# A change to a kernel

A Trainium2 kernel in Tile for eight cores. Each change is traced through the code before it is run; then its result is given, and at the end why.

## The inputs

From the reference program:

~~~python
kernel_name = 'mk_vit_tower_postln_d1_tok_img768_r4_d61e68'
~~~

The reference program's inputs, by name, type and shape, before any split over the cores:

~~~text
x: bfloat16 [64, 224, 224, 3]
L0_tok_W: bfloat16 [192, 768]
L0_tok_b: bfloat16 [192]
L0_tok_cls_token: bfloat16 [1, 1, 192]
L0_tok_pos_embed: bfloat16 [1, 197, 192]
L0_attn_w_in: bfloat16 [768, 192]
L0_attn_w_conv: bfloat16 [384, 1, 4]
L0_attn_w_xproj: bfloat16 [33, 384]
L0_attn_w_dt: bfloat16 [384, 1]
L0_attn_b_dt: bfloat16 [384]
L0_attn_a_log: bfloat16 [384, 16]
L0_attn_d_param: bfloat16 [384]
L0_attn_w_out: bfloat16 [192, 384]
L0_ffn_W_qkv: bfloat16 [576, 192]
L0_ffn_b_qkv: bfloat16 [576]
L0_ffn_W_gate: bfloat16 [8, 192]
L0_ffn_b_gate: bfloat16 [8]
L0_ffn_A: bfloat16 [8, 16, 192]
L0_ffn_B_lora: bfloat16 [8, 576, 16]
L0_ffn_W_proj: bfloat16 [192, 192]
L0_ffn_b_proj: bfloat16 [192]
~~~

## The kernel

This version passes the check below. Parts that the changes do not touch are left out, as marked.

~~~python
from concourse import mybir
BF = mybir.dt.bfloat16
F32 = mybir.dt.float32
F16 = mybir.dt.float16
F32R = mybir.dt.float32r
AL = mybir.AluOpType
AF = mybir.ActivationFunctionType
AX = mybir.AxisListType
NIMG = 8
T = 197
TP = 198
KA, KB = 116, 82
SHIFT = 24.0
QS = (0, 98)
KW = (98, 99)
def input_shard_spec():
    return {"x": (("core_a", "core_b", "hbm"), None, None, None)}
def kernel(tc, ins, outs):
    nc = tc.nc
    out = outs[0]
    mm, tr = nc.tensor.matmul, nc.tensor.transpose
    V, S, G = nc.vector, nc.scalar, nc.gpsimd
    from contextlib import ExitStack
    with ExitStack() as st:
        cp = st.enter_context(tc.sbuf_pool(name="cp", bufs=1))
        wk = st.enter_context(tc.sbuf_pool(name="wk", bufs=2))
        w4 = st.enter_context(tc.sbuf_pool(name="w4", bufs=4))
        pu = st.enter_context(tc.psum_pool(name="pu", bufs=2))
        py = st.enter_context(tc.psum_pool(name="py", bufs=1))
# ... lines 30 to 32 left out
        def psf(p, n):
            t = pm.tile([128, 512], F32, name="mm", tag="mm")
            return t[:p, :n]
        def psb(p, n):
            t = pm.tile([128, 1024], BF, name="mb", tag="mm")
            return t[:p, :n]
        def psh(p, n):
            t = pm.tile([128, 1024], F16, name="mh", tag="mm")
            return t[:p, :n]
        x = ins["x"]
        xts = {}
        def load_x(b):
            for h in range(2):
                t = wk.tile([98, 768], BF, name="xt", tag="xt", bufs=4)
                src = x[b, h * 112:(h + 1) * 112, :, :].rearrange("(i r) (j w) c -> i j r (w c)", r=16, w=16)
                for i in range(7):
                    nc.sync.dma_start(out=t[i * 14:(i + 1) * 14, :].rearrange("p (r q) -> p r q", r=16), in_=src[i])
                xts[b, h] = t
        wtok = ld.tile([96, 2, 768], BF, name="wtok")
        nc.sync.dma_start(out=wtok[:], in_=ins["L0_tok_W"].rearrange("(m p) k -> p m k", p=96))
        load_x(0)
        pos = ld.tile([99, 2, 192], BF, name="pos")
        for h in range(2):
            nc.gpsimd.dma_start(out=pos[:, h, :], in_=ins["L0_tok_pos_embed"][0, QS[h]:QS[h] + 99, :])
        tokb = ld.tile([96, 2], BF, name="tokb")
        nc.gpsimd.dma_start(out=tokb[:], in_=ins["L0_tok_b"].rearrange("(m p) -> p m", p=96))
        clsT = ld.tile([96, 2], BF, name="clsT")
        nc.gpsimd.dma_start(out=clsT[:], in_=ins["L0_tok_cls_token"][0, 0, :].rearrange("(m p) -> p m", p=96))
        win = ld.tile([128, 6, 192], BF, name="win")
        nc.sync.dma_start(out=win[:], in_=ins["L0_attn_w_in"].rearrange("(j p) k -> p j k", p=128))
        wcv = ld.tile([128, 3, 4], BF, name="wcv")
        nc.sync.dma_start(out=wcv[:], in_=ins["L0_attn_w_conv"].rearrange("(j p) o k -> p j (o k)", p=128))
        wxp = ld.tile([33, 384], BF, name="wxp")
        nc.sync.dma_start(out=wxp[:], in_=ins["L0_attn_w_xproj"][:, :])
        wdtb = ld.tile([128, 3], BF, name="wdtb")
        nc.sync.dma_start(out=wdtb[:], in_=ins["L0_attn_w_dt"].rearrange("(j p) o -> p (j o)", p=128))
        bdt = cp.tile([128, 3], BF, name="bdt")
        nc.sync.dma_start(out=bdt[:], in_=ins["L0_attn_b_dt"].rearrange("(j p) -> p j", p=128))
        alog = ld.tile([128, 3, 16], BF, name="alog")
        nc.sync.dma_start(out=alog[:], in_=ins["L0_attn_a_log"].rearrange("(j p) n -> p j n", p=128))
        dpar = ld.tile([128, 3], BF, name="dpar")
        nc.sync.dma_start(out=dpar[:], in_=ins["L0_attn_d_param"].rearrange("(j p) -> p j", p=128))
        load_x(1)
        wout = ld.tile([96, 2, 384], BF, name="wout")
        nc.sync.dma_start(out=wout[:], in_=ins["L0_attn_w_out"].rearrange("(m p) k -> p m k", p=96))
        wqkv = ld.tile([96, 6, 192], BF, name="wqkv")
        nc.sync.dma_start(out=wqkv[:], in_=ins["L0_ffn_W_qkv"].rearrange("(m p) k -> p m k", p=96))
        wg = ld.tile([8, 192], BF, name="wg")
        nc.sync.dma_start(out=wg[:], in_=ins["L0_ffn_W_gate"][:, :])
        la = ld.tile([128, 192], BF, name="la")
        nc.sync.dma_start(out=la[:], in_=ins["L0_ffn_A"].rearrange("n r d -> (n r) d"))
        lb = ld.tile([96, 6, 8, 16], BF, name="lb")
        for j in range(6):
            nc.sync.dma_start(out=lb[:, j], in_=ins["L0_ffn_B_lora"][:, j * 96:(j + 1) * 96, :].rearrange("n p r -> p n r"))
        wpj = ld.tile([96, 2, 192], BF, name="wpj")
        nc.sync.dma_start(out=wpj[:], in_=ins["L0_ffn_W_proj"].rearrange("(m p) k -> p m k", p=96))
        ones = ld.tile([128, 128], BF, name="ones")
        V.memset(ones[:], 1.0)
        ident = cp.tile([128, 128], BF, name="ident")
        G.affine_select(out=ident[:], in_=ones[:], pattern=[[-1, 128]], compare_op=AL.is_equal, fill=0.0, base=0, channel_multiplier=1)
        identf = cp.tile([128, 128], F32, name="identf")
        V.tensor_copy(identf[:], ident[:])
        identh = cp.tile([128, 128], F16, name="identh")
        V.tensor_copy(identh[:], ident[:])
        identr = cp.tile([128, 128], F32R, name="identr")
        V.tensor_copy(identr[:], ident[:])
        identc = cp.tile([128, 96], BF, name="identc")
        V.memset(identc[96:128], 0.0)
        V.tensor_copy(identc[:96], ident[:96, :96])
        mhalf = cp.tile([128, 2], F32, name="mhalf")
        V.memset(mhalf[:], -0.5)
        sht = cp.tile([128, 1], F32, name="sht")
        V.memset(sht[:], -SHIFT)
        wtr = ld.tile([96, 2, 768], BF, name="wtr")
# ... lines 107 to 109 left out
        wtT = cp.tile([128, 6, 192], BF, name="wtT")
# ... lines 111 to 117 left out
        posT = cp.tile([96, 2, T], F32, name="posT")
        ps = psb(96, 400).rearrange("p (m t) -> p m t", m=2)
# ... lines 120 to 122 left out
        tokbf = cp.tile([96, 2], F32, name="tokbf")
# ... lines 124 to 127 left out
        wcvf = ld.tile([128, 3, 4], F32, name="wcvf")
        V.tensor_copy(wcvf[:], wcv[:])
        dgC = cp.tile([128, 3, 4, 128], F32R, name="dgC")
# ... lines 131 to 133 left out
        wiT = cp.tile([128, 2, 768], BF, name="wiT")
# ... lines 135 to 141 left out
        wdt = cp.tile([128, 3], F32, name="wdt")
        V.tensor_copy(wdt[:], wdtb[:])
        onesh = cp.tile([33, 128], F16, name="onesh")
        V.memset(onesh[:], 1.0)
        wxf = cp.tile([128, 3, 80], F32R, name="wxf")
        V.tensor_scalar(wxf[:], ones[:, 0:80].unsqueeze(1).to_broadcast([128, 3, 80]), 0.0, None, op0=AL.mult)
        ps = psb(128, 108).rearrange("p (j k) -> p j k", j=3)
# ... lines 149 to 153 left out
        amat = cp.tile([128, 3, 16], F32, name="amat")
        S.activation(amat[:], alog[:], AF.Exp)
        V.tensor_scalar(amat[:], amat[:], -1.0, None, op0=AL.mult)
        dparf = cp.tile([128, 3], F32, name="dparf")
        V.tensor_copy(dparf[:], dpar[:])
        dgD = cp.tile([128, 3, 128], F32R, name="dgD")
        for j in range(3):
            V.tensor_scalar(dgD[:, j, :], ident[:], dparf[:, j:j + 1], None, op0=AL.mult)
        xT = [cp.tile([128, 6, 2, T], BF, name=f"xT{p}") for p in range(1)]
        ab = [cp.tile([128, 2, 4, TP], F32, name=f"ab{p}") for p in range(3)]
        h1T = [cp.tile([128, 2, T], F16, name=f"h1T{p}") for p in range(3)]
# ... lines 165 to 171 left out
        hhs = [cp.tile([128, 2, 2, TP], BF, name=f"hh{p}") for p in range(3)]
        hls = [cp.tile([128, 2, 2, TP], BF, name=f"hl{p}") for p in range(3)]
# ... lines 174 to 176 left out
        x0r = [cp.tile([128, 2, 4 + TP], F32R, name=f"x0r{p}") for p in range(2)]
        for t in x0r:
            V.tensor_scalar(t[:, :, 0:4], ones[:, 0:8].rearrange("p (a b) -> p a b", a=2), 0.0, None, op0=AL.mult)
        Mp = [[cp.tile([128, 16, k], F16, name=f"M{p}{k}") for k in (KA, KB)] for p in range(4)]
        dTp = [cp.tile([128, 4, 384], F16, name=f"dT{p}") for p in range(2)]
# ... lines 182 to 186 left out
        W = {}
        def late_setup():
            woT = cp.tile([128, 3, 192], F32R, name="woT")
# ... lines 190 to 196 left out
            wq = cp.tile([128, 2, 2, 12, 32], BF, name="wq")
            wv = cp.tile([128, 2, 12, 17], BF, name="wv")
# ... lines 199 to 201 left out
            blq = cp.tile([128, 2, 12, 32], BF, name="blq")
            blv = cp.tile([128, 12, 17], BF, name="blv")
# ... lines 204 to 228 left out
            wga = cp.tile([128, 2, 136], BF, name="wga")
# ... lines 230 to 232 left out
            for m in range(2):
                tr(ps[:, m, 0:8], wg[:, m * 96:(m + 1) * 96], ident[:8, :8])
                tr(ps[:, m, 8:136], la[:, m * 96:(m + 1) * 96], ident[:])
            S.copy(wga[:96], ps)
            yield
            wpT = cp.tile([96, 2, 192], BF, name="wpT")
            ps = psb(96, 384).rearrange("p (m k) -> p m k", m=2)
            for m in range(2):
                for j in range(2):
                    tr(ps[:, m, j * 96:(j + 1) * 96], wpj[:, j, m * 96:(m + 1) * 96], ident[:96, :96])
            S.copy(wpT[:], ps)
            rI = cp.tile([128, 192], BF, name="rI")
            G.memset(rI[96:128], 0.0)
            G.memset(rI[:96, 0:96], 0.0)
            G.tensor_copy(rI[:96, 96:192], ident[:96, :96])
            nc.sync.dma_start(out=rI[96:97, :], in_=ins["L0_ffn_b_proj"].rearrange("(o n) -> o n", o=1))
            W.update(wq=wq, wv=wv, blq=blq, blv=blv, wga=wga, wpT=wpT, rI=rI)
            yield
        def fl(ap):
            return ap.rearrange("p b t -> p (b t)")
        def front(p, r):
            halves = [(bb, h) for bb in range(2) for h in range(2)]
            pend = None
            for bb, h in halves:
                xt = xts[2 * p + bb, h]
                if pend is not None:
                    pend()
                ps = psb(128, 588).rearrange("p (k t) -> p k t", k=6)
                for k in range(6):
                    tr(ps[:, k, :], xt[:, k * 128:(k + 1) * 128], ident[:98, :98])
                dst = xT[0][:, :, bb, 1 + h * 98:1 + h * 98 + 98]
                pend = (lambda d=dst, q=ps: S.copy(d, q))
                yield
            pend()
            if p < 3:
                load_x(2 * p + 2)
                load_x(2 * p + 3)
            yield
            hh, hl = hhs[p % 3], hls[p % 3]
            r.update(hh=hh, hl=hl)
            def embed(m):
                ps = psf(96, 394)
                for k in range(6):
                    mm(ps, wtT[:, k, m * 96:(m + 1) * 96], xT[0][:, k].rearrange("p b t -> p (b t)"), start=(k == 0), stop=(k == 5))
                return ps
            def hadd(m, ps):
                hf = wk.tile([96, 2, T], F32, name="hf", tag="th", bufs=2)
                V.tensor_tensor(hf[:], ps.rearrange("p (b t) -> p b t", b=2), posT[:, m:m + 1, :].to_broadcast([96, 2, T]), op=AL.add)
                return hf
            def hsplit(m, hf):
                S.copy(hh[:96, m, :, 0:T], hf[:])
                G.tensor_tensor(hl[:96, m, :, 0:T], hf[:], hh[:96, m, :, 0:T], op=AL.subtract)
            e0 = embed(0)
            yield
            f0 = hadd(0, e0)
            e1 = embed(1)
            yield
            hsplit(0, f0)
            f1 = hadd(1, e1)
            yield
            hsplit(1, f1)
            yield
            yield from mamba_in(p, r)
        def inproj(r, c):
            ps = psf(128, 2 * TP)
            i = 0
            for m in range(2):
                for t in (r["hh"], r["hl"]):
                    mm(ps, wiT[:, m, c * 128:(c + 1) * 128], fl(t[:, m]), start=(i == 0), stop=(i == 3))
                    i += 1
            return ps
        def silu(dst, ps):
            th = wk.tile([128, 2 * TP], F32, name="th", tag="th", bufs=2)
            S.activation(th[:], ps, AF.Tanh)
            V.scalar_tensor_tensor(dst, th[:], 1.0, ps, op0=AL.add, op1=AL.mult)
        def zgate(r):
            r["zs"] = [None] * 3
            for j in range(3):
                ps = inproj(r, 3 + j)
                yield
                zs = wk.tile([128, 2, TP], F32, name="zs", tag="zs", bufs=3)
                silu(fl(zs[:]), ps)
                r["zs"][j] = zs
                yield
        def mamba_in(p, r):
            xs = [wk.tile([128, 2, TP], F32R, name="xs", tag="xs", bufs=5) for _ in range(3)]
            x0 = [None] * 3
            def split(j, ps):
                x0[j] = x0r[j % 2]
                S.copy(x0[j][:, :, 4:], ps.rearrange("p (b t) -> p b t", b=2))
            def conv(j):
                ps = psf(128, 2 * TP)
                for k in range(4):
                    mm(ps, dgC[:, j, k, :], x0[j][:, :, 1 + k:1 + k + TP], start=(k == 0), stop=(k == 3))
                return ps
            i0 = inproj(r, 0)
            yield
            split(0, i0)
            i1 = inproj(r, 1)
            yield
            split(1, i1)
            c0 = conv(0)
            yield
            silu(fl(xs[0][:]), c0)
            i2 = inproj(r, 2)
            yield
            split(2, i2)
            c1 = conv(1)
            yield
            silu(fl(xs[1][:]), c1)
            c2 = conv(2)
            yield
            silu(fl(xs[2][:]), c2)
            yield
            ps = psf(80, 2 * TP)
            for j in range(3):
                mm(ps, wxf[:, j, :], fl(xs[j][:]), start=(j == 0), stop=(j == 2))
            yield
            pj = wk.tile([80, 2, TP], F16, name="pj", tag="pj")
            S.copy(fl(pj[:]), ps)
            scr = nc.dram_tensor(f"cscr{p}", [2, 16, TP], F16)
            nc.sync.dma_start(out=scr[:, :, :].rearrange("b n t -> n b t"), in_=pj[64:80])
            cbcs = []
            for bb in range(2):
                cbc = wk.tile([128, 16, TP], F16, name="cbc", tag="cbc", bufs=4)
                nc.sync.dma_start(out=cbc[:].rearrange("p n t -> p (n t)"),
                                  in_=scr[bb:bb + 1].rearrange("o n t -> o (n t)").to_broadcast([128, 16 * TP]))
                cbcs.append(cbc)
            yield
            bps = psh(KA, 64).rearrange("p (i b n) -> p i b n", n=16, b=2)
            bT = wk.tile([KA, 2, 2, 16], F16, name="bT", tag="bT")
            for bb in range(2):
                tr(bps[:, 0, bb, :], pj[0:16, bb, 0:KA], identh[:16, :16])
                tr(bps[:KB, 1, bb, :], pj[0:16, bb, KA:TP], identh[:16, :16])
            yield
            V.tensor_copy(bT[:, 0], bps[:, 0])
            V.tensor_copy(bT[:KB, 1], bps[:KB, 1])
            dt = [wk.tile([128, 2, TP], F32, name="dt", tag="dt", bufs=4) for _ in range(3)]
            dtx = wk.tile([128, 3, 2, TP], F16, name="dtx", tag="dtx", bufs=1)
            ps = psf(128, 2 * TP)
            mm(ps, onesh[32:33, :], fl(pj[32:33]), start=True, stop=True)
            yield
            for j in range(3):
                S.activation(fl(dt[j][:]), ps, AF.Softplus, scale=wdt[:, j:j + 1], bias=bdt[:, j:j + 1])
            yield
            Ms = []
            def mk(bb, i):
                if i == 0:
                    Ms.append([])
                k = (KA, KB)[i]
                Mt = Mp[(2 * p + bb) % 4][i]
                G.affine_select(out=Mt[:k], in_=bT[:k, i, bb].unsqueeze(2).to_broadcast([k, 16, k]),
                                pattern=[[0, 16], [-1, k]], compare_op=AL.is_equal, fill=0.0, base=0, channel_multiplier=1)
                Ms[bb].append(Mt)
            V.tensor_tensor(fl(dtx[:, 0]), fl(dt[0][:]), fl(xs[0][:]), op=AL.mult)
            mk(0, 0)
            yield
            V.tensor_tensor(fl(dtx[:, 1]), fl(dt[1][:]), fl(xs[1][:]), op=AL.mult)
            V.tensor_tensor(fl(dtx[:, 2]), fl(dt[2][:]), fl(xs[2][:]), op=AL.mult)
            yield
            dT = dTp[p % 2]
            pend = None
            for bb in range(2):
                for i, (o, k) in enumerate(((0, KA), (KA, KB))):
                    if pend:
                        pend()
                    ps = psh(k, 384)
                    for j in range(3):
                        tr(ps[:, j * 128:(j + 1) * 128], dtx[:, j, bb, o:o + k], identh[:])
                    pend = (lambda d=dT[:k, 2 * bb + i, :], q=ps: S.copy(d, q))
                    if (bb, i) != (0, 0):
                        mk(bb, i)
                    yield
            pend()
            r.update(xs=xs, cbc=cbcs, M=Ms, dt=dt, dT=dT)
            yield
        def dec(g):
            p, q = divmod(g, 24)
            j, q = divmod(q, 8)
            return p, j, q // 2, q % 2
        ub, hb, gb, yb = {}, {}, {}, {}
        def emit_exp(k, half):
            p, j, nq, _ = dec(2 * k)
            a = ab[k % 3]
            for n in (2 * half, 2 * half + 1):
                S.activation(a[:, :, n, 1:], res[p]["dt"][j][:, :, 1:], AF.Exp, scale=amat[:, j, 4 * nq + n:4 * nq + n + 1])
        def emit_u(g):
            p, j, nq, bb = dec(g)
            r = res[p]
            u = pu.tile([128, 1024], F32, name="u")
            MA, MB = r["M"][bb]
            la_ = r["dT"][:, bb * 2, j * 128:(j + 1) * 128]
            lb_ = r["dT"][:, bb * 2 + 1, j * 128:(j + 1) * 128]
            n0 = nq * 4
            uv = u[:, 0:4 * TP].rearrange("p (s t) -> p s t", t=TP)
            mm(uv[:, 0:3, 0:KA], la_, MA[:, n0:n0 + 3, :], start=True, stop=True)
            mm(uv[:, 3, 0:KA], la_, MA[:, n0 + 3, :], start=True, stop=True)
            mm(uv[:, 0:2, KA:], lb_, MB[:, n0:n0 + 2, :], start=True, stop=True)
            mm(uv[:, 2:4, KA:], lb_, MB[:, n0 + 2:n0 + 4, :], start=True, stop=True)
            ub[g] = u
        def emit_scan(g):
            p, j, nq, bb = dec(g)
            H = w4.tile([128, 4, TP], F32R, name="H", bufs=4)
            a = ab[(g // 2) % 3]
            V.tensor_tensor_scan(H[:].rearrange("p s t -> p (s t)"), a[:, bb].rearrange("p s t -> p (s t)"),
                                 ub.pop(g)[:, 0:4 * TP], 0.0, op0=AL.mult, op1=AL.add)
            hb[g] = H
        def emit_mult(g):
            p, j, nq, bb = dec(g)
            H = hb[g]
            G.tensor_tensor(H[:], H[:], res[p]["cbc"][bb][:, 4 * nq:4 * nq + 4, :], op=AL.mult)
        def emit_y(g):
            p, j, nq, bb = dec(g)
            H = hb.pop(g)
            if nq == 0 and bb == 0:
                yps = py.tile([128, 512], F32, name="yps")
                mm(yps[:, :2 * TP], dgD[:, j, :], fl(res[p]["xs"][j][:]), start=True, stop=False)
                yb[0] = yps
            yps = yb[0]
            for s in range(4):
                mm(yps[:, bb * TP:(bb + 1) * TP], identr[:], H[:, s, :], start=False, stop=(nq == 3 and s == 3 and bb == 1))
        def emit_yz(g):
            p, j, nq, bb = dec(g)
            if nq == 3 and bb == 1:
                if j == 0:
                    res[p]["yz"] = wk.tile([128, 3, 2, TP], F32R, name="yz", tag="yz", bufs=1)
                V.tensor_tensor(fl(res[p]["yz"][:, j]), yb[0][:, :2 * TP], fl(res[p]["zs"][j][:]), op=AL.mult)
        def lnorm(ps, dst, box):
            hs = at.tile([99, 2, 192], F32, name="hs", tag="hs")
            dst = hs if dst is None else dst
            box.append(hs)
            S.copy(hs[:], ps)
            stt = w4.tile([99, 2, 6], F32, name="stt")
            mv = w4.tile([99, 2, 2], F32, name="mv")
            rs = w4.tile([99, 2], F32, name="rs")
            for h in range(2):
                V.bn_stats(stt[:, h, :], hs[:, h, :])
                V.bn_aggr(mv[:, h, :], stt[:, h, :])
            yield
            G.tensor_scalar(rs[:], mv[:, :, 1], 1e-5, None, op0=AL.add)
            G.tensor_tensor(rs[:], rs[:], mhalf[:99], op=AL.pow)
            yield
            for h in range(2):
                V.tensor_scalar(dst[:, h, :], hs[:, h, :], mv[:, h, 0:1], rs[:, h:h + 1], op0=AL.subtract, op1=AL.mult)
            yield
        def transp(src, dt_, idn):
            t = pm.tile([128, 512 if dt_ == F32 else 1024], dt_, name="mt", tag="mm")
            ps = t[:96, :400].rearrange("p (m t) -> p m t", m=2)
            for m in range(2):
                for h in range(2):
                    tr(ps[:, m, QS[h]:QS[h] + KW[h]], src[:KW[h], h, m * 96:(m + 1) * 96], idn[:KW[h], :KW[h]])
            return ps[:, :, :T]
        lock = [False]
        def attn(p, bb):
            r = res[p]
            b = 2 * p + bb
            for _ in range(3 * bb):
                yield
            yz = r["yz"]
            mine = at.tile([99, 2, 192], BF, name="mine", tag="mine")
            ps = psf(99, 384).rearrange("p (h e) -> p h e", h=2)
            for h in range(2):
                for j in range(3):
                    mm(ps[:, h, :], yz[:, j, bb, QS[h]:QS[h] + 99], W["woT"][:, j, :], start=(j == 0), stop=False)
                for m in range(2):
                    for i, t in enumerate((r["hh"], r["hl"])):
                        mm(ps[:, h, m * 96:(m + 1) * 96], t[:, m, bb, QS[h]:QS[h] + 99], ident[:, :96], start=False, stop=(m == 1 and i == 1))
            yield
            box = []
            yield from lnorm(ps, None, box)
            h1 = box[0]
            hT1 = h1T[b % 3]
            ps = transp(h1, F32, identf)
            yield
            S.copy(hT1[:96], ps)
            hL = at.tile([96, 2, T], F16, name="hL", tag="hL")
            V.tensor_tensor(hL[:], ps, hT1[:96], op=AL.subtract)
            yield
            ps = psf(99, 272).rearrange("p (h e) -> p h e", h=2)
            for h in range(2):
                for m in range(2):
                    kk = 96 + m
                    mm(ps[:, h, :], hT1[:, m, QS[h]:QS[h] + 99], W["wga"][:, m, :], start=(m == 0), stop=False)
                for m in range(2):
                    mm(ps[:, h, 0:8], hL[:, m, QS[h]:QS[h] + 99], W["wga"][:96, m, 0:8], start=False, stop=(m == 1))
            yield
            gl = at.tile([99, 2, 136], F32, name="gl", tag="gl")
            S.copy(gl[:], ps)
            mx = w4.tile([99, 2, 8], F32, name="mx")
            for h in range(2):
                V.max(mx[:, h, :], gl[:, h, 0:8])
            ex = w4.tile([99, 2, 8], F32, name="ex")
            V.tensor_tensor(ex[:], gl[:, :, 0:8], mx[:, :, 0:1].to_broadcast([99, 2, 8]), op=AL.subtract)
            yield
            S.activation(ex[:], ex[:], AF.Exp)
            sm = w4.tile([99, 2, 1], F32, name="sm")
            V.reduce_sum(sm[:], ex[:], axis=AX.X)
            V.reciprocal(sm[:], sm[:])
            mk = w4.tile([99, 2, 8], F32, name="mk")
            V.tensor_tensor(mk[:], gl[:, :, 0:8], mx[:, :, 1:2].to_broadcast([99, 2, 8]), op=AL.is_ge)
            V.tensor_tensor(mk[:], mk[:], ex[:], op=AL.mult)
            V.tensor_tensor(mk[:], mk[:], sm[:].to_broadcast([99, 2, 8]), op=AL.mult)
            ad = at.tile([99, 2, 128], F16, name="ad", tag="ad")
            for h in range(2):
                V.tensor_tensor(ad[:, h].rearrange("p (n r) -> p n r", r=16), gl[:, h, 8:136].rearrange("p (n r) -> p n r", r=16),
                                mk[:, h, :].unsqueeze(2).to_broadcast([99, 8, 16]), op=AL.mult)
            yield
            ps = psh(128, 200)
            for h in range(2):
                tr(ps[:, QS[h]:QS[h] + KW[h]], ad[:KW[h], h, :], identh[:KW[h], :KW[h]])
            yield
            adT = at.tile([128, T], F16, name="adT", tag="adT")
            S.copy(adT[:], ps[:, :T])
            yield
            ps = psf(99, 408).rearrange("p (h e) -> p h e", h=2)
            for h in range(2):
                for m in range(2):
                    kk = 96 + m
                    mm(ps[:, h, :], hT1[:, m, QS[h]:QS[h] + 99], W["wv"][:, m].rearrange("p h c -> p (h c)"), start=(m == 0), stop=False)
                mm(ps[:, h, :], adT[:, QS[h]:QS[h] + 99], W["blv"][:].rearrange("p h c -> p (h c)"), start=False, stop=True)
            yield
            v = at.tile([99, 2, 12, 17], F16, name="v", tag="v")
            S.copy(v[:].rearrange("p h a c -> p h (a c)"), ps)
            qk = at.tile([128, 3, 2, T], F16, name="qk", tag="qk")
            on = at.tile([99, 2, 12, 16], F16, name="on", tag="on")
            def qkp(g):
                ps = psf(128, 394).rearrange("p (i t) -> p i t", i=2)
                for i in range(2):
                    for m in range(2):
                        kk = 96 + m
                        mm(ps[:, i, :], W["wq"][:, m, i, 4 * g:4 * g + 4].rearrange("p h c -> p (h c)"), hT1[:, m, :], start=(m == 0), stop=False)
                    mm(ps[:, i, :], W["blq"][:, i, 4 * g:4 * g + 4].rearrange("p h c -> p (h c)"), adT[:], start=False, stop=True)
                return ps
            def score(hd):
                g, jj = hd // 4, hd % 4
                ps = psf(99, 394).rearrange("p (k t) -> p k t", k=2)
                for kh in range(2):
                    mm(ps[:, kh, :], qk[32 * jj:32 * jj + 32, g, 1, QS[kh]:QS[kh] + 99], qk[32 * jj:32 * jj + 32, g, 0, :], start=True, stop=True)
                return ps
            def pv(g, P):
                O = pm.tile([128, 512], F32, name="O", tag="mm")
                Ov = O[:99, :136].rearrange("p (h a c) -> p h a c", h=2, c=17)
                for jj in range(4):
                    for qh in range(2):
                        for kh in range(2):
                            mm(Ov[:, qh, jj, :], P[:KW[kh], jj, kh, QS[qh]:QS[qh] + 99], v[:KW[kh], kh, 4 * g + jj, :], start=(kh == 0), stop=(kh == 1))
                return Ov
            def norm(g, Ov):
                rl = w4.tile([99, 2, 4, 1], F32, name="rl")
                V.reciprocal(rl[:], Ov[:, :, :, 16:17])
                V.tensor_tensor(on[:, :, 4 * g:4 * g + 4, :], Ov[:, :, :, 0:16], rl[:].to_broadcast([99, 2, 4, 16]), op=AL.mult)
            q0 = qkp(0)
            yield
            S.copy(qk[:, 0], q0)
            q1 = qkp(1)
            yield
            S.copy(qk[:, 1], q1)
            q2 = qkp(2)
            yield
            S.copy(qk[:, 2], q2)
            sc = score(0)
            yield
            Ps, O = [None] * 3, None
            for hd in range(12):
                g, jj = divmod(hd, 4)
                if jj == 0:
                    Ps[g] = w4.tile([99, 4, 2, T], BF, name="P", bufs=3)
                S.activation(Ps[g][:, jj], sc, AF.Exp, bias=sht[:99], scale=0.25)
                if jj == 3:
                    yield
                    O = pv(g, Ps[g])
                    yield
                    norm(g, O)
                if hd < 11:
                    sc = score(hd + 1)
                yield
            ps = transp(on[:].rearrange("p h a c -> p h (a c)"), F16, identh)
            yield
            oT = at.tile([96, 2, T], F16, name="oT", tag="oT")
            S.copy(oT[:], ps)
            yield
            ps = psf(99, 384).rearrange("p (h e) -> p h e", h=2)
            for h in range(2):
                mm(ps[:, h, :], hT1[:, 1, QS[h]:QS[h] + 99], W["rI"][:], start=True, stop=False)
                for m in range(2):
                    mm(ps[:, h, :], oT[:, m, QS[h]:QS[h] + 99], W["wpT"][:, m, :], start=False, stop=False)
                mm(ps[:, h, 0:96], hT1[:, 0, QS[h]:QS[h] + 99], identc[:], start=False, stop=True)
            yield
            yield from lnorm(ps, mine, [])
            while lock[0]:
                yield
            lock[0] = True
            every = at.tile([99, 8, 384], BF, name="every", tag="every", bufs=1)
# ... lines 626 to 636 left out
        def zfront(p):
            yield from zgate(res[p])
            if p < 3:
                yield from front(p + 1, res[p + 1])
        class Bg:
            def __init__(self, gen, rate):
                self.gen, self.rate, self.acc, self.done = gen, rate, 0.0, False
            def hop(self):
                if not self.done:
                    try:
                        next(self.gen)
                    except StopIteration:
                        self.done = True
                return not self.done
        def drain(bs):
            while any([b.hop() for b in bs]):
                pass
        res = [dict() for _ in range(4)]
        ET = mybir.EngineType
        with tc.manual_schedule(engines={ET.PE, ET.Activation, ET.DVE, ET.Pool}):
            drain([Bg(front(0, res[0]), 1)])
            bg = []
            fronts = None
            setup = Bg(late_setup(), 0.5)
            N = 96
            for half in range(2):
                emit_exp(0, half)
            emit_u(0)
            attns = []
            for i in range(N + 4):
                p, q = divmod(i, 24)
                if i < N and q == 0:
                    drain([b for b in bg if b is fronts])
                    if p == 1:
                        drain([setup])
                        ld_cm.__exit__(None, None, None)
                        at = st.enter_context(tc.sbuf_pool(name="at", bufs=2, reuse_waits="tile"))
                    bg = [b for b in bg if not b.done]
                    if p == 0:
                        bg.append(setup)
                    fronts = Bg(zfront(p), 1.6)
                    bg.append(fronts)
                if q == 4 and p > 0 and i < N:
                    drain(attns)
                    attns = [Bg(attn(p - 1, bb), 1.85 + 0.1 * bb) for bb in range(2)]
                    bg += attns
                if i + 1 < N:
                    if q == 23:
                        drain([fronts])
                    emit_u(i + 1)
                if 0 <= i - 1 < N:
                    emit_mult(i - 1)
                if 0 <= i - 4 < N:
                    emit_yz(i - 4)
                for b in bg:
                    b.acc += b.rate
                    if b.acc >= 1:
                        b.acc -= 1
                        b.hop()
                if i < N:
                    emit_scan(i)
                    k = i // 2 + 1
                    if 2 * k < N:
                        if k % 12 == 0:
                            drain([fronts])
                        emit_exp(k, i % 2)
                if 0 <= i - 3 < N:
                    emit_y(i - 3)
                for b in bg:
                    if b.acc >= 1:
                        b.acc -= 1
                        b.hop()
            drain(attns)
            drain([Bg(attn(3, bb), 1) for bb in range(2)])
~~~

## The check

Each version is built for the chip and then run in the instruction-level simulator with its race detector on. The run must end, and the outputs must be finite and agree with the reference within bounds. A version can fail by a data race, a semaphore race, a deadlock, NaN or inf, wrong values, a read of memory that it has not written, or a refusal by the build. The simulator fills memory that was never written with NaN and refuses most reads of bytes that still belong to an earlier tile. Tile gives a tile its slot at its first write; tiles of one tag take their slots in the order in which the code first writes them, while other ready work may be reordered; a deadlock over slots is found when the kernel is built.

## Change 1, to the kernel above

~~~diff
--- before.py
+++ after.py
@@ -251,53 +251,38 @@
         def fl(ap):
             return ap.rearrange("p b t -> p (b t)")
         def front(p, r):
-            halves = [(bb, h) for bb in range(2) for h in range(2)]
-            pend = None
-            for bb, h in halves:
-                xt = xts[2 * p + bb, h]
-                if pend is not None:
-                    pend()
-                ps = psb(128, 588).rearrange("p (k t) -> p k t", k=6)
-                for k in range(6):
-                    tr(ps[:, k, :], xt[:, k * 128:(k + 1) * 128], ident[:98, :98])
-                dst = xT[0][:, :, bb, 1 + h * 98:1 + h * 98 + 98]
-                pend = (lambda d=dst, q=ps: S.copy(d, q))
-                yield
-            pend()
+            for bb in range(2):
+                for h in range(2):
+                    xt = xts[2 * p + bb, h]
+                    ps = psb(128, 588).rearrange("p (k t) -> p k t", k=6)
+                    for k in range(6):
+                        tr(ps[:, k, :], xt[:, k * 128:(k + 1) * 128], ident[:98, :98])
+                    S.copy(xT[0][:, :, bb, 1 + h * 98:1 + h * 98 + 98], ps)
+                yield
             if p < 3:
                 load_x(2 * p + 2)
                 load_x(2 * p + 3)
-            yield
             hh, hl = hhs[p % 3], hls[p % 3]
             r.update(hh=hh, hl=hl)
-            def embed(m):
+            hf = []
+            for m in range(2):
                 ps = psf(96, 394)
                 for k in range(6):
                     mm(ps, wtT[:, k, m * 96:(m + 1) * 96], xT[0][:, k].rearrange("p b t -> p (b t)"), start=(k == 0), stop=(k == 5))
-                return ps
-            def hadd(m, ps):
-                hf = wk.tile([96, 2, T], F32, name="hf", tag="th", bufs=2)
-                V.tensor_tensor(hf[:], ps.rearrange("p (b t) -> p b t", b=2), posT[:, m:m + 1, :].to_broadcast([96, 2, T]), op=AL.add)
-                return hf
-            def hsplit(m, hf):
-                S.copy(hh[:96, m, :, 0:T], hf[:])
-                G.tensor_tensor(hl[:96, m, :, 0:T], hf[:], hh[:96, m, :, 0:T], op=AL.subtract)
-            e0 = embed(0)
-            yield
-            f0 = hadd(0, e0)
-            e1 = embed(1)
-            yield
-            hsplit(0, f0)
-            f1 = hadd(1, e1)
-            yield
-            hsplit(1, f1)
+                f = wk.tile([96, 2, T], F32, name="hf", tag="th", bufs=2)
+                V.tensor_tensor(f[:], ps.rearrange("p (b t) -> p b t", b=2), posT[:, m:m + 1, :].to_broadcast([96, 2, T]), op=AL.add)
+                hf.append(f)
+            yield
+            for m in range(2):
+                S.copy(hh[:96, m, :, 0:T], hf[m][:])
+                G.tensor_tensor(hl[:96, m, :, 0:T], hf[m][:], hh[:96, m, :, 0:T], op=AL.subtract)
             yield
             yield from mamba_in(p, r)
         def inproj(r, c):
             ps = psf(128, 2 * TP)
             i = 0
-            for m in range(2):
-                for t in (r["hh"], r["hl"]):
+            for t in (r["hh"], r["hl"]):
+                for m in range(2):
                     mm(ps, wiT[:, m, c * 128:(c + 1) * 128], fl(t[:, m]), start=(i == 0), stop=(i == 3))
                     i += 1
             return ps
@@ -309,45 +294,32 @@
             r["zs"] = [None] * 3
             for j in range(3):
                 ps = inproj(r, 3 + j)
-                yield
                 zs = wk.tile([128, 2, TP], F32, name="zs", tag="zs", bufs=3)
                 silu(fl(zs[:]), ps)
                 r["zs"][j] = zs
                 yield
         def mamba_in(p, r):
             xs = [wk.tile([128, 2, TP], F32R, name="xs", tag="xs", bufs=5) for _ in range(3)]
-            x0 = [None] * 3
-            def split(j, ps):
-                x0[j] = x0r[j % 2]
-                S.copy(x0[j][:, :, 4:], ps.rearrange("p (b t) -> p b t", b=2))
+            def xin(j):
+                S.copy(x0r[j % 2][:, :, 4:], inproj(r, j).rearrange("p (b t) -> p b t", b=2))
             def conv(j):
                 ps = psf(128, 2 * TP)
                 for k in range(4):
-                    mm(ps, dgC[:, j, k, :], x0[j][:, :, 1 + k:1 + k + TP], start=(k == 0), stop=(k == 3))
-                return ps
-            i0 = inproj(r, 0)
-            yield
-            split(0, i0)
-            i1 = inproj(r, 1)
-            yield
-            split(1, i1)
-            c0 = conv(0)
-            yield
-            silu(fl(xs[0][:]), c0)
-            i2 = inproj(r, 2)
-            yield
-            split(2, i2)
-            c1 = conv(1)
-            yield
-            silu(fl(xs[1][:]), c1)
-            c2 = conv(2)
-            yield
-            silu(fl(xs[2][:]), c2)
+                    mm(ps, dgC[:, j, k, :], x0r[j % 2][:, :, 1 + k:1 + k + TP], start=(k == 0), stop=(k == 3))
+                silu(fl(xs[j][:]), ps)
+            xin(0)
+            yield
+            conv(0)
+            xin(1)
+            yield
+            conv(1)
+            xin(2)
+            yield
+            conv(2)
             yield
             ps = psf(80, 2 * TP)
             for j in range(3):
                 mm(ps, wxf[:, j, :], fl(xs[j][:]), start=(j == 0), stop=(j == 2))
-            yield
             pj = wk.tile([80, 2, TP], F16, name="pj", tag="pj")
             S.copy(fl(pj[:]), ps)
             scr = nc.dram_tensor(f"cscr{p}", [2, 16, TP], F16)
@@ -359,19 +331,19 @@
                                   in_=scr[bb:bb + 1].rearrange("o n t -> o (n t)").to_broadcast([128, 16 * TP]))
                 cbcs.append(cbc)
             yield
+            while p > 0 and now[0] < 24 * (p - 1) + 15:
+                yield
             bps = psh(KA, 64).rearrange("p (i b n) -> p i b n", n=16, b=2)
             bT = wk.tile([KA, 2, 2, 16], F16, name="bT", tag="bT")
             for bb in range(2):
                 tr(bps[:, 0, bb, :], pj[0:16, bb, 0:KA], identh[:16, :16])
                 tr(bps[:KB, 1, bb, :], pj[0:16, bb, KA:TP], identh[:16, :16])
-            yield
             V.tensor_copy(bT[:, 0], bps[:, 0])
             V.tensor_copy(bT[:KB, 1], bps[:KB, 1])
             dt = [wk.tile([128, 2, TP], F32, name="dt", tag="dt", bufs=4) for _ in range(3)]
             dtx = wk.tile([128, 3, 2, TP], F16, name="dtx", tag="dtx", bufs=1)
             ps = psf(128, 2 * TP)
             mm(ps, onesh[32:33, :], fl(pj[32:33]), start=True, stop=True)
-            yield
             for j in range(3):
                 S.activation(fl(dt[j][:]), ps, AF.Softplus, scale=wdt[:, j:j + 1], bias=bdt[:, j:j + 1])
             yield
@@ -384,26 +356,21 @@
                 G.affine_select(out=Mt[:k], in_=bT[:k, i, bb].unsqueeze(2).to_broadcast([k, 16, k]),
                                 pattern=[[0, 16], [-1, k]], compare_op=AL.is_equal, fill=0.0, base=0, channel_multiplier=1)
                 Ms[bb].append(Mt)
-            V.tensor_tensor(fl(dtx[:, 0]), fl(dt[0][:]), fl(xs[0][:]), op=AL.mult)
             mk(0, 0)
-            yield
-            V.tensor_tensor(fl(dtx[:, 1]), fl(dt[1][:]), fl(xs[1][:]), op=AL.mult)
-            V.tensor_tensor(fl(dtx[:, 2]), fl(dt[2][:]), fl(xs[2][:]), op=AL.mult)
+            for j in range(3):
+                V.tensor_tensor(fl(dtx[:, j]), fl(dt[j][:]), fl(xs[j][:]), op=AL.mult)
             yield
             dT = dTp[p % 2]
-            pend = None
             for bb in range(2):
                 for i, (o, k) in enumerate(((0, KA), (KA, KB))):
-                    if pend:
-                        pend()
+                    if (bb, i) != (0, 0):
+                        mk(bb, i)
                     ps = psh(k, 384)
                     for j in range(3):
                         tr(ps[:, j * 128:(j + 1) * 128], dtx[:, j, bb, o:o + k], identh[:])
-                    pend = (lambda d=dT[:k, 2 * bb + i, :], q=ps: S.copy(d, q))
-                    if (bb, i) != (0, 0):
-                        mk(bb, i)
-                    yield
-            pend()
+                    S.copy(dT[:k, 2 * bb + i, :], ps)
+                    if i == 0 or bb == 0:
+                        yield
             r.update(xs=xs, cbc=cbcs, M=Ms, dt=dt, dT=dT)
             yield
         def dec(g):
@@ -467,11 +434,11 @@
             rs = w4.tile([99, 2], F32, name="rs")
             for h in range(2):
                 V.bn_stats(stt[:, h, :], hs[:, h, :])
+            for h in range(2):
                 V.bn_aggr(mv[:, h, :], stt[:, h, :])
             yield
             G.tensor_scalar(rs[:], mv[:, :, 1], 1e-5, None, op0=AL.add)
             G.tensor_tensor(rs[:], rs[:], mhalf[:99], op=AL.pow)
-            yield
             for h in range(2):
                 V.tensor_scalar(dst[:, h, :], hs[:, h, :], mv[:, h, 0:1], rs[:, h:h + 1], op0=AL.subtract, op1=AL.mult)
             yield
@@ -486,8 +453,6 @@
         def attn(p, bb):
             r = res[p]
             b = 2 * p + bb
-            for _ in range(3 * bb):
-                yield
             yz = r["yz"]
             mine = at.tile([99, 2, 192], BF, name="mine", tag="mine")
             ps = psf(99, 384).rearrange("p (h e) -> p h e", h=2)
@@ -497,13 +462,11 @@
                 for m in range(2):
                     for i, t in enumerate((r["hh"], r["hl"])):
                         mm(ps[:, h, m * 96:(m + 1) * 96], t[:, m, bb, QS[h]:QS[h] + 99], ident[:, :96], start=False, stop=(m == 1 and i == 1))
-            yield
             box = []
             yield from lnorm(ps, None, box)
             h1 = box[0]
             hT1 = h1T[b % 3]
             ps = transp(h1, F32, identf)
-            yield
             S.copy(hT1[:96], ps)
             hL = at.tile([96, 2, T], F16, name="hL", tag="hL")
             V.tensor_tensor(hL[:], ps, hT1[:96], op=AL.subtract)
@@ -511,11 +474,9 @@
             ps = psf(99, 272).rearrange("p (h e) -> p h e", h=2)
             for h in range(2):
                 for m in range(2):
-                    kk = 96 + m
                     mm(ps[:, h, :], hT1[:, m, QS[h]:QS[h] + 99], W["wga"][:, m, :], start=(m == 0), stop=False)
                 for m in range(2):
                     mm(ps[:, h, 0:8], hL[:, m, QS[h]:QS[h] + 99], W["wga"][:96, m, 0:8], start=False, stop=(m == 1))
-            yield
             gl = at.tile([99, 2, 136], F32, name="gl", tag="gl")
             S.copy(gl[:], ps)
             mx = w4.tile([99, 2, 8], F32, name="mx")
@@ -526,11 +487,11 @@
             yield
             S.activation(ex[:], ex[:], AF.Exp)
             sm = w4.tile([99, 2, 1], F32, name="sm")
-            V.reduce_sum(sm[:], ex[:], axis=AX.X)
-            V.reciprocal(sm[:], sm[:])
             mk = w4.tile([99, 2, 8], F32, name="mk")
             V.tensor_tensor(mk[:], gl[:, :, 0:8], mx[:, :, 1:2].to_broadcast([99, 2, 8]), op=AL.is_ge)
+            V.reduce_sum(sm[:], ex[:], axis=AX.X)
             V.tensor_tensor(mk[:], mk[:], ex[:], op=AL.mult)
+            V.reciprocal(sm[:], sm[:])
             V.tensor_tensor(mk[:], mk[:], sm[:].to_broadcast([99, 2, 8]), op=AL.mult)
             ad = at.tile([99, 2, 128], F16, name="ad", tag="ad")
             for h in range(2):
@@ -540,17 +501,14 @@
             ps = psh(128, 200)
             for h in range(2):
                 tr(ps[:, QS[h]:QS[h] + KW[h]], ad[:KW[h], h, :], identh[:KW[h], :KW[h]])
-            yield
             adT = at.tile([128, T], F16, name="adT", tag="adT")
             S.copy(adT[:], ps[:, :T])
             yield
             ps = psf(99, 408).rearrange("p (h e) -> p h e", h=2)
             for h in range(2):
                 for m in range(2):
-                    kk = 96 + m
                     mm(ps[:, h, :], hT1[:, m, QS[h]:QS[h] + 99], W["wv"][:, m].rearrange("p h c -> p (h c)"), start=(m == 0), stop=False)
                 mm(ps[:, h, :], adT[:, QS[h]:QS[h] + 99], W["blv"][:].rearrange("p h c -> p (h c)"), start=False, stop=True)
-            yield
             v = at.tile([99, 2, 12, 17], F16, name="v", tag="v")
             S.copy(v[:].rearrange("p h a c -> p h (a c)"), ps)
             qk = at.tile([128, 3, 2, T], F16, name="qk", tag="qk")
@@ -559,16 +517,15 @@
                 ps = psf(128, 394).rearrange("p (i t) -> p i t", i=2)
                 for i in range(2):
                     for m in range(2):
-                        kk = 96 + m
                         mm(ps[:, i, :], W["wq"][:, m, i, 4 * g:4 * g + 4].rearrange("p h c -> p (h c)"), hT1[:, m, :], start=(m == 0), stop=False)
                     mm(ps[:, i, :], W["blq"][:, i, 4 * g:4 * g + 4].rearrange("p h c -> p (h c)"), adT[:], start=False, stop=True)
-                return ps
-            def score(hd):
+                S.copy(qk[:, g], ps)
+            def score(hd, P):
                 g, jj = hd // 4, hd % 4
                 ps = psf(99, 394).rearrange("p (k t) -> p k t", k=2)
                 for kh in range(2):
                     mm(ps[:, kh, :], qk[32 * jj:32 * jj + 32, g, 1, QS[kh]:QS[kh] + 99], qk[32 * jj:32 * jj + 32, g, 0, :], start=True, stop=True)
-                return ps
+                S.activation(P[:, jj], ps, AF.Exp, bias=sht[:99], scale=0.25)
             def pv(g, P):
                 O = pm.tile([128, 512], F32, name="O", tag="mm")
                 Ov = O[:99, :136].rearrange("p (h a c) -> p h a c", h=2, c=17)
@@ -576,38 +533,36 @@
                     for qh in range(2):
                         for kh in range(2):
                             mm(Ov[:, qh, jj, :], P[:KW[kh], jj, kh, QS[qh]:QS[qh] + 99], v[:KW[kh], kh, 4 * g + jj, :], start=(kh == 0), stop=(kh == 1))
-                return Ov
-            def norm(g, Ov):
                 rl = w4.tile([99, 2, 4, 1], F32, name="rl")
                 V.reciprocal(rl[:], Ov[:, :, :, 16:17])
                 V.tensor_tensor(on[:, :, 4 * g:4 * g + 4, :], Ov[:, :, :, 0:16], rl[:].to_broadcast([99, 2, 4, 16]), op=AL.mult)
-            q0 = qkp(0)
-            yield
-            S.copy(qk[:, 0], q0)
-            q1 = qkp(1)
-            yield
-            S.copy(qk[:, 1], q1)
-            q2 = qkp(2)
-            yield
-            S.copy(qk[:, 2], q2)
-            sc = score(0)
-            yield
-            Ps, O = [None] * 3, None
-            for hd in range(12):
-                g, jj = divmod(hd, 4)
-                if jj == 0:
-                    Ps[g] = w4.tile([99, 4, 2, T], BF, name="P", bufs=3)
-                S.activation(Ps[g][:, jj], sc, AF.Exp, bias=sht[:99], scale=0.25)
-                if jj == 3:
+            yield
+            qkp(0)
+            yield
+            qkp(1)
+            yield
+            P = w4.tile([99, 4, 2, T], BF, name="P", bufs=3)
+            score(0, P)
+            score(1, P)
+            yield
+            qkp(2)
+            yield
+            score(2, P)
+            score(3, P)
+            yield
+            for g in range(3):
+                old = P
+                pv(g, old)
+                if g < 2:
+                    P = w4.tile([99, 4, 2, T], BF, name="P", bufs=3)
+                    score(4 * g + 4, P)
                     yield
-                    O = pv(g, Ps[g])
+                    score(4 * g + 5, P)
+                    score(4 * g + 6, P)
                     yield
-                    norm(g, O)
-                if hd < 11:
-                    sc = score(hd + 1)
+                    score(4 * g + 7, P)
                 yield
             ps = transp(on[:].rearrange("p h a c -> p h (a c)"), F16, identh)
-            yield
             oT = at.tile([96, 2, T], F16, name="oT", tag="oT")
             S.copy(oT[:], ps)
             yield
@@ -617,7 +572,6 @@
                 for m in range(2):
                     mm(ps[:, h, :], oT[:, m, QS[h]:QS[h] + 99], W["wpT"][:, m, :], start=False, stop=False)
                 mm(ps[:, h, 0:96], hT1[:, 0, QS[h]:QS[h] + 99], identc[:], start=False, stop=True)
-            yield
             yield from lnorm(ps, mine, [])
             while lock[0]:
                 yield
@@ -635,9 +589,16 @@
                 nc.sync.dma_start(out=ov[QS[h]:QS[h] + KW[h], :, b, :], in_=ev[:KW[h], :, h, :])
             yield
         def zfront(p):
-            yield from zgate(res[p])
-            if p < 3:
-                yield from front(p + 1, res[p + 1])
+            z = zgate(res[p])
+            for _ in range(2):
+                next(z)
+                yield
+            f = front(p + 1, res[p + 1]) if p < 3 else iter([0] * 5)
+            for _ in range(4):
+                next(f)
+                yield
+            yield from z
+            yield from f
         class Bg:
             def __init__(self, gen, rate):
                 self.gen, self.rate, self.acc, self.done = gen, rate, 0.0, False
@@ -652,59 +613,53 @@
             while any([b.hop() for b in bs]):
                 pass
         res = [dict() for _ in range(4)]
+        now = [0]
         ET = mybir.EngineType
         with tc.manual_schedule(engines={ET.PE, ET.Activation, ET.DVE, ET.Pool}):
             drain([Bg(front(0, res[0]), 1)])
-            bg = []
-            fronts = None
+            bg, fronts, attns = [], None, []
             setup = Bg(late_setup(), 0.5)
             N = 96
             for half in range(2):
                 emit_exp(0, half)
             emit_u(0)
-            attns = []
             for i in range(N + 4):
                 p, q = divmod(i, 24)
+                now[0] = i
                 if i < N and q == 0:
-                    drain([b for b in bg if b is fronts])
                     if p == 1:
                         drain([setup])
                         ld_cm.__exit__(None, None, None)
                         at = st.enter_context(tc.sbuf_pool(name="at", bufs=2, reuse_waits="tile"))
                     bg = [b for b in bg if not b.done]
+                    fronts = Bg(zfront(p), 1)
+                    bg.append(fronts)
                     if p == 0:
                         bg.append(setup)
-                    fronts = Bg(zfront(p), 1.6)
-                    bg.append(fronts)
                 if q == 4 and p > 0 and i < N:
                     drain(attns)
-                    attns = [Bg(attn(p - 1, bb), 1.85 + 0.1 * bb) for bb in range(2)]
+                    attns = [Bg(attn(p - 1, bb), 1) for bb in range(2)]
                     bg += attns
                 if i + 1 < N:
-                    if q == 23:
+                    if q == 22:
                         drain([fronts])
                     emit_u(i + 1)
-                if 0 <= i - 1 < N:
-                    emit_mult(i - 1)
+                if i < N:
+                    k = i // 2 + 1
+                    if 2 * k < N:
+                        emit_exp(k, i % 2)
                 if 0 <= i - 4 < N:
                     emit_yz(i - 4)
+                if i < N:
+                    emit_scan(i)
                 for b in bg:
                     b.acc += b.rate
                     if b.acc >= 1:
                         b.acc -= 1
                         b.hop()
-                if i < N:
-                    emit_scan(i)
-                    k = i // 2 + 1
-                    if 2 * k < N:
-                        if k % 12 == 0:
-                            drain([fronts])
-                        emit_exp(k, i % 2)
+                if 0 <= i - 1 < N:
+                    emit_mult(i - 1)
                 if 0 <= i - 3 < N:
                     emit_y(i - 3)
-                for b in bg:
-                    if b.acc >= 1:
-                        b.acc -= 1
-                        b.hop()
             drain(attns)
             drain([Bg(attn(3, bb), 1) for bb in range(2)])
~~~

### Trace

1. The hunks in order.
   - `front`: transposes and copies of `xT[0]` no longer deferred; `embed/hadd/hsplit` inlined; tags "mm", "th" (`hf`), buffers `hh/hl`.
   - `inproj`: accumulation order of `hh/hl` against `m`.
   - `zgate`: one yield per `j`; tags "th", "zs".
   - `mamba_in`: `xin`/`conv` over `x0r[j % 2]`; yields removed; a new loop on `now[0]`; `dt`, `dtx`, `mk`, `dT` regrouped.
   - `lnorm`, `attn`: yields removed, the `3 * bb` offset removed, softmax reordered, `score` writes `P` directly, `pv` normalises at once; tags "P", "mm", "at" tags.
   - `zfront`: interleaves `zgate` and `front`.
   - Main loop: `now`, rates 1, a drain at `q == 22`, `emit_exp` and `emit_scan` ahead of the hops, `emit_mult` after them.

2. Hop table. `fronts` has rate 1 and a single hop point, so one hop per `i`. For phase p, with offset q:
   - q=0, 1: zgate j=0, 1.
   - q=2, 3: the two `bb` halves of `front(p+1)`; q=4: embed; q=5: `hh/hl`.
   - q=6: zgate j=2.
   - q=7: `z` ends and `xin(0)` runs; q=8: conv 0 and `xin(1)`; q=9: conv 1 and `xin(2)`; q=10: conv 2.
   - q=11: `pj` and `cbc`; q=12 to 14 wait.
   - q=15: `bT`, `dt`; q=16: `dtx`; q=17 to 20: `dT`, then `r.update`; q=21: end.

   `front` yields exactly four times before `mamba_in`, matching `for _ in range(4): next(f)`. For p=3, `iter([0] * 5)` supplies the four `next` calls and one more. No StopIteration escapes.

3. Can the new wait loop spin for ever inside a drain? `while p > 0 and now[0] < 24 * (p - 1) + 15` in `front(p+1)` compares with 24p+15. The drain stands at `q == 22`, so `now[0]` = 24p+22. For `front(0)` the test stops at `p > 0`, and `now = [0]` is set before that drain. It terminates.

4. Is the next phase ready when it is used? At i=22, `drain([fronts])` precedes `emit_u(23)` and `emit_exp(12, 0)`, the first reader of `res[1]["dt"]`. `emit_u(24)` follows at i=23. The same holds at 46 and 70; at 94 the drain finds `zfront(3)` already finished. The removed drains at `q == 0` and `k % 12 == 0` are covered by this one.

5. "dt", four slots. At q=15 three new tiles are written. Old j=1 is last read by `emit_exp` at q=13 (k=12p+7, half 1), old j=0 at q=5. Only j=2 (last read q=21) remains, so 3+1=4. The wait to 15 is what makes this true: at q=12 old j=1 would still have had a later read. No slot wait points forward.

6. "xs", five slots. `xs[2]` is first written at q=9 or later (`conv(2)` at q=10). Old j=0 is last read in `emit_y` at q=3; old j=1 at q=11 and j=2 at q=19 are still live. That makes 2+3=5. It fits.

7. "zs", three slots. At q=0, old j=2 awaits `emit_yz` at q=3; old j=1 was read five iterations before the phase. New j=0 and j=1 make three. New j=2 comes at q=6, after q=3. Its own reader for j=0 is at q=11. It fits.

8. "th", two slots shared by `hf` and `silu`. Both `hf` tiles live from q=4 to q=5. Does a `silu` fall between? zgate j=1 is at q=1 and j=2 at q=6, in the same generator, so no. Whether the omitted part of `late_setup` uses this tag is not visible.

9. The fixed buffers.
   - `x0r`: `conv(0)` reads `x0r[0]` at q=8; `xin(2)` rewrites it at q=9 after `conv(0)` was emitted; `x0r[1]` likewise alternates correctly.
   - `hhs[(p+1) % 3]` is written at q=5; its earlier reader `attn(p-2)` was drained at q=4.
   - `M` and `dT` of phase p+1 are different tiles from those of phase p.
   - `mk(0, 0)`, then (0,1), (1,0), (1,1): `Ms[bb]` keeps its order, and `bT` is written before each.

10. Scan pipeline with `emit_scan(i)` now ahead of `emit_mult(i-1)`. "H" has four slots: at scan(i), H(i-1), H(i-2), H(i-3) are live, since `emit_y(i-3)` comes later in the same iteration, and H(i-4) was read by `emit_y` at iteration i-1. Exactly four. mult(i-1) still precedes y(i-1), emitted at i+2. The loop to i=99 covers mult 95 at 96, y 95 at 98, yz 95 at 99.
    For `u`, two slots: `emit_u(i+1)` needs scan(i-1), already emitted. For `ab`, exp writes index k=i//2+1 and scan reads i//2, different modulo 3; the previous user k-3 is scanned.

11. `yps`, one slot. At i=g+3 with nq=0, bb=0, `emit_yz(g-1)` is called above `emit_y(g)` in the same iteration, so `yb[0]` is still the old tile and is read before the new `start=True`. At i=11: yz(7), then y(8). Holds.

12. `yz`, one slot, and attention start. `attn(p-1)` is created at q=4 and both generators make their first hop at that iteration, reading `yz` for bb=0 and 1. The last part of that `yz` was written at q=3, and the next allocation is at q=11. Dropping the `3 * bb` offset only moves bb=1's read earlier. It closes.

13. PSUM "mm" tiles. The pool line is left out, but every changed `psf/psb/psh` tile is now read before its generator yields: `split` became `xin`, `score` ends in `S.activation`, `pv` ends with the reciprocal and multiply. So no tile is held across another generator's allocation, and a reader is always emitted before the next tile. Different `score` row tiles go into different tiles, and two live tiles never share a bank. In `transp(h1, F32, identf)` both S and V read `ps`; V also reads `hT1[:96]`, which that S copy writes, so the bank reads are ordered.
    Does the second `start=True` in a bank, h=1 after h=0, destroy h=0's sum? The Trainium skill on PSUM says `first_mm` clears bits and not data; h=0's group is finished, and nothing adds to it later. Its values stay.

14. "P", three slots, both attentions in lockstep. bb0 takes slot 0, bb1 slot 1. At g=0, bb0 reads slot 0 in `pv` and opens slot 2; bb1 reads slot 1 and opens slot 0, already released by bb0's `pv`. At g=1, bb0 reads slot 2 and opens slot 1; bb1 reads slot 0 and opens slot 2. At g=2 both only read. Every released slot has its `pv` emitted earlier.
    Coverage: heads 0 to 3 precede `pv(0)`; 4 to 7 precede `pv(1)`; 8 to 11 precede `pv(2)`. `qkp(2)` precedes score 8. All four `P[:, jj]` are written.

15. Other attention tags. `hs`: two first tiles, whose last reads (`transp`) come before the second `lnorm`; two slots suffice. The other "at" tags have one tile per attention, and `drain(attns)` at q=4 separates phases. In softmax, `mk` is made before `reduce_sum`, but `sm` is summed and inverted before its multiply. `bn_aggr` still follows `bn_stats`; `rs` is computed before use. `kk` was never read.
    `while lock[0]` spins only while the other generator, hopped in the same drain, holds the lock; the release is in omitted, unchanged lines.

16. `inproj` sums the same four products in another order, still `start` at i=0 and `stop` at i=3. Only rounding differs. Inlined `embed` keeps its start/stop, and `xT[0]` is written at q=2 and 3 before it. `load_x` follows the last transposes of the four `xt` tiles. No pool grows.

17. Weighing. No forward slot wait, unready name or stale read was found. The riskiest new access is the `dt` write at q=15, with exactly four live tiles; `while p > 0 and now[0] < 24 * (p - 1) + 15` closes it. The forecast is a pass; the remaining doubt lies in omitted lines of `late_setup`, the pool setup and the output tail.

Verdict before the run: it passes the check (chance of passing: 89 in 100).

### Result

The version passed the check.

## Why change 1 passed

A near version deadlocked:

~~~text
concourse.bass_interp.DeadlockException: Deadlock detected!
Tile th_755 (needed by I-756, InstActivation from kernel.py::291) is waiting for a slot of tag 'th' (without tag= or offset=, a tile's tag is its name) of pool 'wk' (bufs=2); all of that tag's slots are held by hf_724, hf_733.
Tile u_792 (needed by I-793, InstMatmult from kernel.py::395) is waiting for a slot of tag 'u' (without tag= or offset=, a tile's tag is its name) of pool 'pu' (bufs=2); all of that tag's slots are held by u_740, u_774.
[cut]
~~~

From that version to this one:

~~~diff
--- before.py
+++ after.py
@@ -594,6 +594,6 @@
                 next(z)
                 yield
-            f = front(p + 1, res[p + 1]) if p < 3 else iter([0] * 4)
-            for _ in range(3):
+            f = front(p + 1, res[p + 1]) if p < 3 else iter([0] * 5)
+            for _ in range(4):
                 next(f)
                 yield
~~~

The place that could most easily break is the interleaving in `zfront`. Tag "th" has two slots, shared by `hf` in `front` and by the Tanh tile of `silu`. `front` yields right after both `hf` tiles are written and emits their last readers, `S.copy(hh[:96, m, :, 0:T], hf[m][:])` and the `hl` subtraction, only on its next resumption. Any `silu` emitted between them finds both slots taken, by tiles whose readers come later in the emitted order.

`for _ in range(4): next(f)` keeps this right. The four resumptions are the two `bb` halves, the embed, and the `hh/hl` split. Only then does `yield from z` emit `zgate` j=2.

The near version stopped at `range(3)`, after the embed. Its message fits: `th_755`, needed by an `InstActivation`, waits while `hf_724` and `hf_733` hold both slots. Counted from the diff's hunk header, which puts `r["zs"] = [None] * 3` at line 294, line 291 is `S.activation(th[:], ps, AF.Tanh)` in `silu`, and with `range(3)` the first `silu` emitted after both `hf` tiles is that of `zgate` j=2. The blocked `u_792` is likely a consequence: the scans that would free `u` sit behind the stuck vector work.

The rule comes from the message and the checker's statement: slots of a tag are given in code order at first write, and a cycle over slots is found at the build.

On a chip. No chip run of this version is shown, and a pass in the simulator leaves that open.

The trace in hindsight. The forecast was right. Step 8 decided it, resting on step 2's count: four yields of `front` before `mamba_in`, so both `hf` tiles live only from q=4 to q=5, with `zgate` j=1 at q=1 and j=2 at q=6. Step 17 ranked the `dt` write at q=15 as riskiest; the near run shows the "th" order was just as thin. The recount of dt (3+1), xs (2+3), H (four) and P (three) agrees with the code. The pass settles, for the checker, the doubts about the left-out lines: `late_setup` in step 8, the pool line in step 13, the lock release in step 15.

To carry over. When generators that share a small tag are interleaved by a fixed count of `next` calls, count the yields and check that no other writer of that tag is emitted between a full set of tiles and their last readers.
